# A change to a kernel

A Trainium2 kernel in raw Bass. Each change is traced through the code before it is run; then its result is given, and at the end why.

## The inputs

From the reference program:

~~~python
kernel_name = 'mk_dlrm_tower_d1_rec_r8_18cb6b'
~~~

The reference program's inputs, by name, type and shape:

~~~text
dense_ctx: float32 [2048, 16]
ids: int32 [2048, 32]
tbl_0: float32 [125000, 16]
tbl_1: float32 [12500, 16]
tbl_2: float32 [1000, 16]
tbl_3: float32 [1000, 16]
tbl_4: float32 [12500, 16]
tbl_5: float32 [1250, 16]
tbl_6: float32 [125000, 16]
tbl_7: float32 [12500, 16]
tbl_8: float32 [1000, 16]
tbl_9: float32 [1250, 16]
tbl_10: float32 [1250, 16]
tbl_11: float32 [1000, 16]
tbl_12: float32 [1250, 16]
tbl_13: float32 [1250, 16]
tbl_14: float32 [1250, 16]
tbl_15: float32 [125000, 16]
tbl_16: float32 [1000, 16]
tbl_17: float32 [125000, 16]
tbl_18: float32 [1250, 16]
tbl_19: float32 [12500, 16]
tbl_20: float32 [12500, 16]
tbl_21: float32 [1000, 16]
tbl_22: float32 [1000, 16]
tbl_23: float32 [12500, 16]
tbl_24: float32 [125000, 16]
tbl_25: float32 [12500, 16]
tbl_26: float32 [1250, 16]
tbl_27: float32 [1250, 16]
tbl_28: float32 [1000, 16]
tbl_29: float32 [125000, 16]
tbl_30: float32 [1000, 16]
tbl_31: float32 [12500, 16]
W_top1: float32 [208, 512]
b_top1: float32 [512]
W_top2: float32 [512, 256]
b_top2: float32 [256]
W_top3: float32 [256, 1]
L0_rec_W0: float32 [32, 32, 64]
L0_rec_W1: float32 [32, 64, 64]
L0_rec_W2: float32 [32, 64, 64]
~~~

## The kernel

This version passes the check below. Lines that stand in the diff are not repeated here, as marked.

~~~python
from contextlib import ExitStack
import concourse.bass as bass
# ... lines 3 to 9 stand in the diff
ALU = mybir.AluOpType
AXIS = mybir.AxisListType
B, M, D, K = 2048, 32, 16, 64
NB = 128
BT = B // NB
BLK = 512
BLOCKS = B * D // BLK
PAIRS = BLOCKS // 2
H1, H2, ND = 512, 256, 16
ST = 5
GT = 4
UNITS = BLOCKS * GT
OFF = 6
LAST = UNITS + OFF
# ... lines 24 to 32 stand in the diff
def pieces_at():
    at = {}
    for g, (first, tiles) in enumerate(GROUPS[:-1]):
        start = 16 * (first + tiles - 1) + 31
        for q in range(PIECES):
            if g < 3:
                at[start + 8 * (q // 2) + 2 * (q % 2), 2] = (g, q)
            else:
                at[start - 7 + q, 2] = (g, q)
    return at
PIECES_AT = pieces_at()
HALF = BLK // 2
def halved(layer, s):
    return (layer, s) in ((1, 0), (2, BLOCKS - 1))
def next_pair(n):
    return (n // 8 + 1, n % 8) if n // 8 + 1 < PAIRS else (None, None)
def tower(nc, dense_t, ids, tables, w_top1, b_top1, w_top2, b_top2, w_top3, w0_pairs, w0_all, w1, w2,
          sel_sums, identity, x0_rows, out):
    with ExitStack() as ctx:
        def sb(name, shape, dt=FP32):
            return ctx.enter_context(nc.sbuf_tensor(name, shape, dt))
        def pb(name, shape):
# ... lines 55 to 63 stand in the diff
        wt2 = sb("wt2", [128, H1 // 128, H2])
        wt3 = sb("wt3", [128, H2 // 128])
# ... lines 66 to 73 stand in the diff
        zin = sb("zin", [128, 6, BLK])
        x3f = sb("x3f", [128, 4, BLK])
        x3 = x3f[0:K, :, :]
        fields = x3f[96:128, 0:2, :]
        z12 = sb("z12", [128, 2, 4 * NB])
        z3d = sb("z3d", [K + ND + 1, 2, 4 * NB])
        h1 = sb("h1", [128, H1 // 128, 4 * NB])
# ... lines 81 to 89 stand in the diff
        at += K
# ... lines 91 to 119 stand in the diff
        s_kept = [sem(f"rows_kept{i}") for i in range(KEPT)]
        s_prod = {1: sem("prod1_ready"), 2: sem("prod2_ready")}
        s_done = {1: sem("unit1_done"), 2: sem("unit2_done")}
        s_x = {1: sem("x1_ready"), 2: sem("x2_ready")}
        s_xz = {1: sem("x1_taken"), 2: sem("x2_taken"), 3: sem("x3_taken")}
        s_zp = sem("z12_pair_added")
        s_zt = sem("z12_folding")
        s_z12 = sem("z12_ready")
        s_z3p = sem("z3_pair_added")
        s_z3t = sem("z3_folding")
        s_z3 = sem("z3_ready")
        s_z3l = sem("z3_last_folding")
# ... lines 132 to 137 stand in the diff
            sp.dma_start(idx[:, 0, :], ids[0:NB, :]).then_inc(s_ids0, 16)
            sp.dma_start(ident, identity).then_inc(s_const, 16)
            sp.dma_start(sums_raw, sel_sums).then_inc(s_const, 16)
            sp.dma_start(idx[:, 1:BT, :], ids[NB:B, :].rearrange("(t p) f -> p t f", p=NB)).then_inc(s_ids, 16)
            for l, w in ((1, w1), (2, w2)):
                for lo, r in ((0, 0), (32, 1), (64, 1), (96, 0)):
                    sp.dma_start(wk[l][lo:lo + 32, :, :],
                                 w.rearrange("(r t) h k -> r h t k", r=2)[r, lo % 64:lo % 64 + 32])\
                        .then_inc(s_w12, 16)
            sp.dma_start(wt_a[:, :], w_top1[0:2 * K, :]).then_inc(s_wtop, 16)
            sp.dma_start(wt_b[0:K + ND, :], w_top1[2 * K:3 * K + ND, :]).then_inc(s_wtop, 16)
            sp.dma_start(wt_b[K + ND:K + ND + 1, :], b_top1.rearrange("(a n) -> a n", a=1)).then_inc(s_wtop, 16)
            sp.dma_start(wt2[:, :, :], w_top2.rearrange("(k p) n -> p k n", p=128)).then_inc(s_wtop, 16)
            sp.dma_start(wt3[:, :], w_top3.rearrange("(k p) n -> p (k n)", p=128),
                         allow_slow_non_contiguous=True).then_inc(s_wtop, 16)
# ... lines 153 to 161 stand in the diff
                if n >= KEPT:
                    sp.wait_ge(s_prod[2], n - KEPT + 1)
                for r, lo, hi in PARTS:
                    row = 16 * r + GT * g
                    sp.dma_start(
                        kept[lo:hi, n % KEPT, :, :].rearrange("p a n -> p (a n)"),
                        x0_rows[s // 2, s % 2:s % 2 + 1, row:row + GT, :].rearrange("j m n -> j (m n)")
                        .to_broadcast([hi - lo, GT * BLK])).then_inc(s_kept[n % KEPT], 16)
            def store_y(g):
                first, tiles = GROUPS[g]
                if g < LAST_GROUP:
                    sp.wait_ge(s_taken, 7 * g + 7)
                    sp.dma_start(out.rearrange("(t p) one -> p (t one)", p=NB)[:, first:first + tiles],
                                 y[:, first:first + tiles], allow_slow_non_contiguous=True).then_inc(s_out, 16)
                else:
# ... lines 177 to 186 stand in the diff
                store_y(g)
            sp.wait_ge(s_out, 16 * len(GROUPS))
# ... lines 189 to 202 stand in the diff
                pool.wait_ge(s_xz[2], 2 * pair + 2)
                pool.tensor_tensor(zin[:, a, :], zin[:, a, :], zin[:, a + 1, :], ALU.add).then_inc(s_zp, 1)
            def z12_fold(t):
                a, b = 2 * (2 * t % 3), 2 * ((2 * t + 1) % 3)
                pool.wait_ge(s_zp, 2 * t + 2)
                pool.tensor_tensor(zin[:, a, :], zin[:, a, :], zin[:, b, :], ALU.add).then_inc(s_zt, 1)
                pool.wait_ge(s_zt, 2 * t + 1)
                pool.tensor_tensor(zin[:, a, 0:2 * NB], zin[:, a, 0:2 * NB], zin[:, a, 2 * NB:4 * NB],
                                   ALU.add).then_inc(s_zt, 1)
                pool.wait_ge(s_zt, 2 * t + 2)
                g = [i for i, (first, tiles) in enumerate(GROUPS) if first <= t < first + tiles][0]
                c = (t - GROUPS[g][0]) * NB
                if g >= 2:
                    pool.wait_ge(s_ev, 7 * (g - 2) + 4)
                pool.tensor_tensor(z12[:, g % 2, c:c + NB], zin[:, a, 0:NB], zin[:, a, NB:2 * NB],
                                   ALU.add).then_inc(s_z12, 1)
            def z3_pair(pair):
                a = 2 * (pair % 2)
                pool.wait_ge(s_xz[3], 2 * pair + 2)
                pool.tensor_tensor(x3[:, a, :], x3[:, a, :], x3[:, a + 1, :], ALU.add).then_inc(s_z3p, 1)
            def z3_last_but_one():
                pool.wait_ge(s_z3p, PAIRS - 1)
                pool.wait_ge(s_xz[3], BLOCKS - 1)
                pool.tensor_tensor(x3[:, 0, :], x3[:, 0, :], x3[:, 2, :], ALU.add).then_inc(s_z3t, 1)
                pool.wait_ge(s_z3t, 2 * BT - 1)
                pool.tensor_tensor(x3[:, 0, 0:2 * NB], x3[:, 0, 0:2 * NB], x3[:, 0, 2 * NB:4 * NB],
                                   ALU.add).then_inc(s_z3t, 1)
                pool.wait_ge(s_z3t, 2 * BT)
                pool.tensor_tensor(x3[:, 0, 0:NB], x3[:, 0, 0:NB], x3[:, 0, NB:2 * NB], ALU.add).then_inc(s_z3t, 1)
            def z3_fold(t):
                pool.wait_ge(s_z3p, 2 * t + 2)
                pool.tensor_tensor(x3[:, 0, :], x3[:, 0, :], x3[:, 2, :], ALU.add).then_inc(s_z3t, 1)
                pool.wait_ge(s_z3t, 2 * t + 1)
                pool.tensor_tensor(x3[:, 0, 0:2 * NB], x3[:, 0, 0:2 * NB], x3[:, 0, 2 * NB:4 * NB],
                                   ALU.add).then_inc(s_z3t, 1)
                pool.wait_ge(s_z3t, 2 * t + 2)
                g = [i for i, (first, tiles) in enumerate(GROUPS) if first <= t < first + tiles][0]
                c = (t - GROUPS[g][0]) * NB
                if g >= 2:
                    pool.wait_ge(s_ev, 7 * (g - 2) + 4)
                pool.tensor_tensor(z3d[0:K, g % 2, c:c + NB], x3[:, 0, 0:NB], x3[:, 0, NB:2 * NB],
                                   ALU.add).then_inc(s_z3, 1)
            pool.wait_ge(s_ids0, 16)
# ... lines 246 to 256 stand in the diff
                if s < BLOCKS and s % 4 == 3:
                    z12_fold(s // 4)
                if s > 0 and (s - 1) % 2 and s < BLOCKS:
# ... lines 260 to 265 stand in the diff
            act.dma_start(pairs_in, w0_pairs).then_inc(s_w0, 16)
            act.dma_start(all_in, w0_all).then_inc(s_w0, 16)
            def load_dense(g):
                first, tiles = GROUPS[g]
                if g >= 2:
# ... lines 271 to 300 stand in the diff
                if s:
                    act.wait_ge(s_prod[1], 4 * s)
# ... lines 303 to 308 stand in the diff
            def take_x2(s):
                act.wait_ge(s_done[1], 4 * s + 4)
                if s:
                    act.wait_ge(s_prod[2], 4 * s)
                if halved(1, s):
                    src = [(accs[64 * c:64 * c + 64, s % 2, 0:HALF], slice(HALF * c, HALF * c + HALF))
                           for c in range(2)]
                else:
                    src = [(accs[0:64, s % 2, :], slice(0, BLK))]
                for half in range(2):
                    for bank, cols in src:
                        last = nc.scalar.activation(xp[2][64 * half:64 * half + 64, cols], bank, ACT.Relu)
                last.then_inc(s_x[2], 1)
                if s >= 6:
                    act.wait_ge(s_z12, (s - 6) // 4 + 1)
                for bank, cols in src:
                    last = nc.scalar.activation(zin[64:128, s % 6, cols], bank, ACT.Relu)
                last.then_inc(s_xz[2], 1)
            def take_x3(s):
                act.wait_ge(s_done[2], 4 * s + 4)
                if s >= 4:
                    act.wait_ge(s_z3, s // 4)
                if halved(2, s):
                    for c in range(2):
                        last = nc.scalar.activation(x3[:, s % 4, HALF * c:HALF * c + HALF],
                                                    accs[64 * c:64 * c + 64, s % 2, 0:HALF], ACT.Relu)
                else:
                    last = nc.scalar.activation(x3[:, s % 4, :], accs[64:128, s % 2, :], ACT.Relu)
                last.then_inc(s_xz[3], 1)
            def take_event(g, e):
                first, tiles = GROUPS[g]
                n = tiles * NB
                act.wait_ge(s_ev, 7 * g + e + 1)
                if e < 4:
                    nc.scalar.activation(h1[:, e, 0:n], exch[:, 0:n], ACT.Relu).then_inc(s_taken, 1)
                elif e < 6:
                    nc.scalar.activation(h2[:, e - 4, 0:n], exch[:, 0:n], ACT.Relu,
                                         bias=bt2[:, e - 4:e - 3]).then_inc(s_taken, 1)
                else:
                    nc.scalar.copy(y[:, first:first + tiles], exch[:, 0:tiles]).then_inc(s_taken, 1)
                if e == 3 and g + 2 < len(GROUPS):
                    load_dense(g + 2)
            def take_last(e):
                act.wait_ge(s_ev, 7 * LAST_GROUP + e + 1)
                if e == 0:
                    nc.scalar.activation(h1[:, :, 0:NB], exch[:, :].rearrange("p (c n) -> p c n", n=NB),
                                         ACT.Relu).then_inc(s_taken, 1)
                elif e < 3:
                    nc.scalar.activation(h2[:, e - 1, 0:NB], wide[:, e - 1, 0:NB], ACT.Relu,
                                         bias=bt2[:, e - 1:e]).then_inc(s_taken, 1)
                else:
# ... lines 360 to 386 stand in the diff
                            take_event(g, min(q, 6))
                        elif q % 2:
                            take_event(g, 4 + (q - 4) // 2)
            take_x3(BLOCKS - 1)
            for e in range(4):
                take_last(e)
        @block.vector
# ... lines 394 to 400 stand in the diff
            nc.vector.tensor_reduce(wsum, all_in.rearrange("p m k -> p k m"), AXIS.X, ALU.add).then_inc(s_wadd, 1)
            dve.wait_ge(s_wadd, 2)
            nc.vector.tensor_scalar(u[:, :, :], twice, 0.5, None, ALU.mult).then_inc(s_wadd, 1)
# ... lines 404 to 414 stand in the diff
                                        ALU.add).then_inc(s_z3l, 1)
                dve.wait_ge(s_z3l, 1)
                nc.vector.tensor_tensor(x3[:, 3, 0:NB], x3[:, 3, 0:NB], x3[:, 3, NB:2 * NB],
                                        ALU.add).then_inc(s_z3l, 1)
                dve.wait_ge(s_z3l, 2)
                dve.wait_ge(s_z3t, 2 * BT + 1)
                g = LAST_GROUP
                dve.wait_ge(s_ev, 7 * (g - 2) + 4)
# ... lines 423 to 483 stand in the diff
                if i == 0:
                    pe.wait_ge(s_prod[layer], q + 1)
                if t == 0 and s >= 2:
                    pe.wait_ge(s_xz[layer + 1], s - 1)
                if t == 0 and (layer, s) in ((2, 0), (2, BLOCKS - 1)):
                    pe.wait_ge(s_xz[2], s + 1)
                if halved(layer, s):
                    for c in range(2):
                        last = mm(accs[64 * c:64 * c + 64, s % 2, 0:HALF], wk[layer][:, t, :],
                                  prod[layer][:, q % BUFS[layer], i, HALF * c:HALF * c + HALF],
                                  start=t == 0, stop=t == 15)
                else:
                    last = mm(accs[64 * (layer - 1):64 * layer, s % 2, :], wk[layer][:, t, :],
                              prod[layer][:, q % BUFS[layer], i, :], start=t == 0, stop=t == 15)
                if i == GT - 1:
                    last.then_inc(s_done[layer], 1)
            def h1_rows(g, q, at):
                n = GROUPS[g][1] * NB
                for src, w in ((z12[:, g % 2, 0:n], wt_a), (z3d[:, g % 2, 0:n], wt_b)):
                    for c in range(2):
                        col = 128 * q + 64 * c
                        last = mm(exch[64 * c:64 * c + 64, at:at + n], w[:, col:col + 64], src,
                                  start=w is wt_a, stop=w is wt_b)
                return last
            def h2_rows(g, j, bank, steps):
                n = GROUPS[g][1] * NB
                for k in steps:
                    for c in range(2):
                        col = 128 * j + 64 * c
                        last = mm(bank[64 * c:64 * c + 64, 0:n], wt2[:, k, col:col + 64], h1[:, k, 0:n],
                                  start=k == 0, stop=k == 3)
                return last
            def y_rows(g):
                for t in range(GROUPS[g][1]):
                    for k in range(2):
                        for c in range(2):
                            b = t * NB + 64 * c
                            last = mm(exch[64 * c:64 * c + 64, t:t + 1], h2[:, k, b:b + 64],
                                      wt3[:, k:k + 1], start=k == 0, stop=k == 1)
                return last
            def sums_ready(g):
                first, tiles = GROUPS[g]
                pe.wait_ge(s_dense[g % 2], 16 * (g // 2 + 1))
                pe.wait_ge(s_z12, first + tiles)
                pe.wait_ge(s_z3, first + tiles)
            def piece(g, q):
                if q < 4 or q % 2 == 0:
                    e = 7 * g + (q if q < 4 else q // 2 + 2)
                    if e:
                        pe.wait_ge(s_taken, e)
                if q == 0:
                    sums_ready(g)
                if q < 4:
                    h1_rows(g, q, 0).then_inc(s_ev, 1)
                elif q < 8:
                    last = h2_rows(g, (q - 4) // 2, exch, (0, 1) if q % 2 == 0 else (2, 3))
                    if q % 2:
                        last.then_inc(s_ev, 1)
# ... lines 542 to 569 stand in the diff
            pe.wait_ge(s_taken, 7 * g)
            sums_ready(g)
            for q in range(4):
                last = h1_rows(g, q, q * NB)
            last.then_inc(s_ev, 1)
            pe.wait_ge(s_taken, 7 * g + 1)
            for j in range(2):
                h2_rows(g, j, wide[:, j, :], range(4)).then_inc(s_ev, 1)
            pe.wait_ge(s_taken, 7 * g + 3)
            for k in range(2):
                last = mm(exch[0:1, 0:NB], wt3[:, k:k + 1], h2[:, k, 0:NB], start=k == 0, stop=k == 1)
            last.then_inc(s_ev, 1)
def kernel(**inputs):
    import numpy as _np
    import concourse.bacc as _bacc
    from concourse import mybir as _mybir
    from concourse.bass_utils import run_bass_kernel_spmd as _run
    nc = _bacc.Bacc("TRN2", target_bir_lowering=False, num_devices=1)
    arrays = {}
    def dram(name, a):
        a = _np.ascontiguousarray(a)
        arrays[f"in_{name}"] = a
        return nc.dram_tensor(f"in_{name}", a.shape, _mybir.dt.from_np(a.dtype), kind="ExternalInput").ap()
    args = {n: dram(n, inputs[n]) for n in inputs if n not in ("dense_ctx", "L0_rec_W0")}
# ... lines 594 to 609 stand in the diff
    out = nc.dram_tensor("out_0", (B, 1), FP32, kind="ExternalOutput").ap()
    tower(nc, dram("dense_t", dense_t), args["ids"], [args[f"tbl_{f}"] for f in range(M)],
          args["W_top1"], args["b_top1"], args["W_top2"], args["b_top2"], args["W_top3"],
          dram("w0_pairs", w0_pairs), dram("w0_all", w0_all), args["L0_rec_W1"], args["L0_rec_W2"],
          dram("sel_sums", sel_sums),
          dram("identity", _np.eye(128, dtype=_np.float32)), x0_rows, out)
    r = _run(nc, [arrays], core_ids=[0])
    return r.results[0]["out_0"]
~~~

## The check

Each version is built for the chip and then run in the instruction-level simulator with its race detector on. The run must end, and the outputs must be finite and agree with the reference within bounds. A version can fail by a data race, a semaphore race, a deadlock, NaN or inf, wrong values, a read of memory that it has not written, or a refusal by the build. The simulator fills memory that was never written with NaN and refuses most reads of bytes that still belong to an earlier tile.

## Change 1, to the kernel above

~~~diff
--- before.py
+++ after.py
@@ -3,7 +3,7 @@
 import numpy as np
 from concourse import mybir
 FP32 = mybir.dt.float32
-F32R = mybir.dt.float32r
+BF16 = mybir.dt.bfloat16
 I32 = mybir.dt.int32
 U32 = mybir.dt.uint32
 ACT = mybir.ActivationFunctionType
@@ -24,9 +24,21 @@
 KEPT = 10
 PARTS = [(1, 32, 96), (0, 0, 32), (0, 96, 128)]
 BUFS = {1: 3, 2: 2}
-TURN_AT = (0, 0)
-SUMS_AT = {(1, 0): 0, (1, 3): 1, (2, 2): 2, (3, 1): 3, (4, 0): 4}
-L0_AT = {(3, 0): 0, (3, 2): 1, (4, 1): 2, (4, 3): 3, (5, 1): 4}
+MADE = GT
+EARLY = 24
+WARM = 12
+TURN_AT = {1: (1, 3), 2: (3, 0)}
+SUMS_AT = {1: [(2, 1), (4, 0), (4, 3), (5, 1), (5, 3)], 2: [(3, 2), (4, 0), (4, 2), (5, 0), (5, 2)]}
+L0_AT = {1: [(4, 1), (4, 3), (5, 1), (5, 3), (6, 1)], 2: [(4, 1), (4, 3), (5, 1), (5, 3), (6, 1)]}
+X1_AT = {1: (6, 2), 2: (6, 2)}
+for later in range(3, PAIRS):
+    TURN_AT[later] = (0, 0)
+    SUMS_AT[later] = [(1, 0), (1, 3), (2, 2), (3, 1), (4, 0)]
+    L0_AT[later] = [(3, 0), (3, 2), (4, 1), (4, 3), (5, 1)]
+    X1_AT[later] = (6, 0)
+SPLIT_AT = {1: (9, 10), 2: (4, 5)}
+for later in range(3, BT):
+    SPLIT_AT[later] = (1, 4)
 PIECES = 9
 GROUPS = [(0, 4), (4, 4), (8, 4), (12, 3), (15, 1)]
 LAST_GROUP = len(GROUPS) - 1
@@ -55,9 +67,9 @@
             return ctx.enter_context(nc.psum_tensor(name, shape, FP32))
         def sem(name):
             return ctx.enter_context(nc.semaphore(name))
-        ident_r = sb("ident_r", [128, 128], F32R)
-        sums = sb("sums", [128, ST, 128], F32R)
-        u = sb("u", [128, ST, K])
+        ident_b = sb("ident_b", [128, 128], BF16)
+        sums = sb("sums", [128, ST, 128], BF16)
+        u = sb("u", [128, ST + 1, K])
         wk = {1: sb("w1s", [128, 16, K]), 2: sb("w2s", [128, 16, K])}
         wt_a = sb("wt_a", [128, H1])
         wt_b = sb("wt_b", [K + ND + 1, H1])
@@ -66,8 +78,9 @@
         bt2 = sb("bt2", [128, H2 // 128])
         idx = sb("idx", [128, BT, M], I32)
         emb = [sb(f"emb{i}", [128, M, D]) for i in range(2)]
-        parts = sb("parts", [128, D, 2, M], F32R)
-        x0 = [sb(f"x0_{i}", [128, BLK], F32R) for i in range(2)]
+        parts = sb("parts", [128, D, 4, M], BF16)
+        rest = sb("rest", [128, D, M])
+        x0 = [sb(f"x0_{i}", [128, 2, BLK], BF16) for i in range(2)]
         sq = [sb(f"sq{i}", [128, 2, BLK]) for i in range(2)]
         prod = {l: sb(f"prod{l}", [128, BUFS[l], GT, BLK]) for l in (1, 2)}
         kept = sb("kept", [128, KEPT, GT, BLK])
@@ -81,9 +94,10 @@
         h2 = sb("h2", [128, H2 // 128, 4 * NB])
         y = sb("y", [128, BT])
         y_last = sb("y_last", [1, NB])
+        rows = MADE * GT
         flat = prod[1][:, :, :, :].rearrange("p a b n -> p (a b n)")
-        pairs_in = flat[:, 0:2 * ST * K].rearrange("p (a t k) -> p a t k", a=2, t=ST)
-        at = 2 * ST * K
+        pairs_in = flat[:, 0:2 * (ST + 1) * K].rearrange("p (a t k) -> p a t k", a=2, t=ST + 1)
+        at = 2 * (ST + 1) * K
         all_in = flat[0:M, at:at + 2 * M * K].rearrange("p (m k) -> p m k", k=K)
         at += 2 * M * K
         wsum = flat[0:M, at:at + K]
@@ -91,29 +105,47 @@
         ident = flat[:, at:at + 128]
         flat = prod[2][:, :, :, :].rearrange("p a b n -> p (a b n)")
         sums_raw = flat[:, 0:ST * 128].rearrange("p (t c) -> p t c", c=128)
-        twice = flat[:, ST * 128:ST * 128 + ST * K].rearrange("p (t k) -> p t k", k=K)
-        xp = {1: pb("xp1", [128, BLK]), 2: pb("xp2", [128, BLK])}
+        twice = flat[:, ST * 128:ST * 128 + (ST + 1) * K].rearrange("p (t k) -> p t k", k=K)
+        pick = flat[:, 1024:1024 + rows * 64].bitcast(BF16).rearrange("p (b c) -> p b c", c=128)
+        xp1 = pb("xp1", [128, BLK])
         accs = pb("accs", [128, 2, BLK])
         acc0 = pb("acc0", [128, BLK])
         wide = pb("wide", [128, 2, BLK])
-        exch = pb("exch", [128, BLK])
+        xe = pb("xe", [128, 2, BLK])
+        xp = {1: xp1[:, :], 2: xe[:, 0, :]}
+        exch = xe[:, 1, :]
         s_ids0 = sem("ids_first_loaded")
         s_ids = sem("ids_loaded")
         s_const = sem("consts_loaded")
         s_w0 = sem("w0_loaded")
         s_w12 = sem("w12_loaded")
         s_wtop = sem("wtop_loaded")
+        s_early = sem("early_fields_gathered")
         s_gather = [sem(f"gathered{i}") for i in range(2)]
         s_sel = sem("selectors_ready")
         s_dense = [sem(f"dense_loaded{i}") for i in range(2)]
         s_wadd = sem("w0_added")
         s_u = sem("u_ready")
+        s_pick = sem("row_selectors_ready")
+        s_zero = sem("fourth_place_zero")
+        s_high0 = sem("first_high_ready")
+        s_rest0 = sem("first_rest_ready")
+        s_mid0 = sem("first_middle_ready")
+        s_low0 = sem("first_low_ready")
+        s_turn0 = sem("first_turned")
+        s_x0a = sem("first_block_turned_copied")
+        s_x0b = sem("second_block_turned_copied")
+        s_sum0 = sem("first_sums_ready")
+        s_sq0 = sem("first_squares_ready")
+        s_made = sem("row_made")
+        s_madea = sem("row_kept_by_act")
+        s_madeb = sem("row_kept_by_dve")
         s_high = sem("high_ready")
+        s_rest = sem("rest_ready")
+        s_mid = sem("middle_ready")
         s_low = sem("low_ready")
         s_wide = sem("wide_ready")
         s_took = sem("wide_taken")
-        s_high0 = sem("first_high_ready")
-        s_low0 = sem("first_low_ready")
         s_fields0 = sem("first_fields_copied")
         s_l0 = sem("l0_tile_done")
         s_stored = sem("fields_stored")
@@ -132,6 +164,13 @@
         s_ev = sem("event_ready")
         s_taken = sem("event_taken")
         s_out = sem("out_stored")
+        sum_banks = [wide, xe, accs, xe, accs]
+        row_banks = [wide[:, 0, :], wide[:, 1, :], xe[:, 0, :], xe[:, 1, :], accs[:, 1, :]]
+        by_dve = (1, 3)
+        early, late = slice(0, EARLY), slice(EARLY, M)
+        first_splits = [(slice(0, D), early), (slice(0, D // 2), late), (slice(D // 2, D), late)]
+        def act_rows(b):
+            return b - sum(r < b for r in by_dve)
         block = ctx.enter_context(nc.Block())
         @block.sync
         def _(sp):
@@ -153,9 +192,10 @@
             sp.dma_start(bt2[:, :], b_top2.rearrange("(k p) -> p k", p=128),
                          allow_slow_non_contiguous=True).then_inc(s_wtop, 16)
             def store_fields(p):
-                sp.wait_ge(s_took, 6 * p + 2)
                 if p == 0:
                     sp.wait_ge(s_fields0, 1)
+                else:
+                    sp.wait_ge(s_took, 6 * (p - 1) + 2)
                 sp.dma_start(x0_rows[p].rearrange("j m n -> m j n"), fields).then_inc(s_stored, 16)
             def keep_rows(n):
                 s, g = n // 4, n % 4
@@ -177,10 +217,10 @@
                     sp.wait_ge(s_taken, 7 * g + 4)
                     sp.dma_start(out.rearrange("b one -> one b")[:, first * NB:B], y_last[:, :]).then_inc(s_out, 16)
             store_fields(0)
-            for n in range(UNITS):
+            for n in range(MADE, UNITS):
                 if n == 8 or (n % 8 == 6 and 6 < n and n // 8 + 1 < PAIRS):
                     store_fields((n + 2) // 8)
-                if n % 8 == 0:
+                if n % 8 == 0 or n == MADE:
                     sp.wait_ge(s_stored, 16 * (n // 8 + 1))
                 keep_rows(n)
             for g in range(len(GROUPS)):
@@ -189,14 +229,25 @@
         @block.gpsimd
         def _(pool):
             def gather(t, lo, hi):
-                if lo == 0 and t >= 2:
-                    pool.wait_ge(s_high, t - 1)
-                    pool.wait_ge(s_low, t - 1)
+                if lo == 0 and t == 2:
+                    pool.wait_ge(s_high0, len(first_splits))
+                    pool.wait_ge(s_rest0, len(first_splits))
+                elif lo == 0 and t > 2:
+                    pool.wait_ge(s_high, t - 2)
+                    pool.wait_ge(s_rest, t - 2)
                 for m in range(lo, hi):
                     pool.indirect_dma_start(
                         emb[t % 2][:, m, :], None, tables[m],
                         bass.IndirectOffsetOnAxis(ap=idx[:, t, m:m + 1].bitcast(U32), axis=0)
-                    ).then_inc(s_gather[t % 2], 16)
+                    ).then_inc(s_early if t == 0 and m < EARLY else s_gather[t % 2], 16)
+            def split_rest(t):
+                pool.wait_ge(s_high, t)
+                pool.tensor_tensor(rest[:, :, :], emb[t % 2][:, :, :].rearrange("p m d -> p d m"),
+                                   parts[:, :, 0, :], ALU.subtract).then_inc(s_rest, 1)
+            def split_low(t):
+                pool.wait_ge(s_mid, t)
+                pool.tensor_tensor(parts[:, :, 2, :], rest[:, :, :], parts[:, :, 1, :],
+                                   ALU.subtract).then_inc(s_low, 1)
             def z12_pair(pair):
                 a = 2 * (pair % 3)
                 pool.wait_ge(s_xz[1], 2 * pair + 2)
@@ -246,11 +297,19 @@
             gather(0, 0, M)
             pool.wait_ge(s_ids, 16)
             gather(1, 0, M)
+            split_rest(1)
+            split_low(1)
+            gather(2, 0, M)
             for s in range(BLOCKS + 1):
+                if s == 4:
+                    split_rest(2)
+                    split_low(2)
+                if s % 4 == 0 and s > 4 and s // 4 + 1 < BT:
+                    split_rest(s // 4 + 1)
+                if s % 4 == 1 and s > 4 and s // 4 + 1 < BT:
+                    split_low(s // 4 + 1)
                 t, quarter = (s + 2) // 4, (s + 2) % 4
-                if t + 2 < BT:
-                    if s == 0:
-                        gather(2, 0, M // 2)
+                if s > 4 and t + 2 < BT:
                     gather(t + 2, quarter * M // 4, (quarter + 1) * M // 4)
                 if s < BLOCKS and s % 2:
                     z12_pair(s // 2)
@@ -260,6 +319,8 @@
                     z3_pair((s - 1) // 2)
                 if s > 0 and (s - 1) % 4 == 3 and s < BLOCKS:
                     z3_fold((s - 1) // 4)
+                if s == 4:
+                    gather(3, 0, 3 * M // 4)
             z3_last_but_one()
         @block.scalar
         def _(act):
@@ -271,30 +332,47 @@
                     act.wait_ge(s_ev, 7 * (g - 2) + 4)
                 act.dma_start(z3d[K:K + ND + 1, g % 2, 0:tiles * NB],
                               dense_t[:, first * NB:(first + tiles) * NB]).then_inc(s_dense[g % 2], 16)
-            def split_first_high():
-                act.wait_ge(s_gather[0], 16 * M)
-                for half, signal in ((slice(0, D // 2), s_high0), (slice(D // 2, D), s_high)):
-                    nc.scalar.copy(parts[:, half, 0, :], emb[0][:, :, half].rearrange("p m d -> p d m"))\
-                        .then_inc(signal, 1)
+            def split_first_high(k):
+                d, m = first_splits[k]
+                if k == 0:
+                    act.wait_ge(s_early, 16 * EARLY)
+                elif k == 1:
+                    act.wait_ge(s_gather[0], 16 * (M - EARLY))
+                nc.scalar.copy(parts[:, d, 0, m], emb[0][:, m, d].rearrange("p m d -> p d m")).then_inc(s_high0, 1)
+            def split_first_mid(k):
+                d, m = first_splits[k]
+                act.wait_ge(s_rest0, k + 1)
+                nc.scalar.copy(parts[:, d, 1, m], rest[:, d, m]).then_inc(s_mid0, 1)
+            def first_square(t):
+                if t >= 2:
+                    act.wait_ge(s_l0, t - 1)
+                act.wait_ge(s_sum0, t + 1)
+                n = 2 if t < ST - 1 else 1
+                nc.scalar.activation(sq[t % 2][:, 0:n, :], sum_banks[t][:, 0:n, :], ACT.Square).then_inc(s_sq0, 1)
+            def keep_made(b):
+                act.wait_ge(s_made, b + 1)
+                nc.scalar.copy(kept[:, b // GT, b % GT, :], row_banks[b % len(row_banks)]).then_inc(s_madea, 1)
             def split_high(t):
-                act.wait_ge(s_gather[t % 2], 16 * M * (t // 2 + 1))
+                tile0 = M - EARLY if t % 2 == 0 else M
+                act.wait_ge(s_gather[t % 2], 16 * (tile0 + M * (t // 2)))
                 nc.scalar.copy(parts[:, :, 0, :], emb[t % 2][:, :, :].rearrange("p m d -> p d m"))\
                     .then_inc(s_high, 1)
+            def split_mid(t):
+                act.wait_ge(s_rest, t)
+                nc.scalar.copy(parts[:, :, 1, :], rest[:, :, :]).then_inc(s_mid, 1)
             def take_x0(p):
-                act.wait_ge(s_wide, 6 * p + 1)
-                nc.scalar.copy(x0[p % 2][:, :], wide[:, 0, :]).then_inc(s_took, 1)
+                act.wait_ge(s_wide, 6 * (p - 1) + 1)
+                nc.scalar.copy(x0[p % 2][:, :, :], wide[:, :, :]).then_inc(s_took, 1)
             def square(p, t):
                 k = ST * p + t
                 if k >= 2:
                     act.wait_ge(s_l0, k - 1)
-                act.wait_ge(s_wide, 6 * p + 2 + t)
-                if t == 0 and p == 0:
-                    nc.scalar.copy(fields[:, 0, :], wide[0:M, 0, :])
-                    act.wait_ge(s_fields0, 1)
-                elif t == 0:
+                act.wait_ge(s_wide, 6 * (p - 1) + 2 + t)
+                if t == 0:
                     act.wait_ge(s_stored, 16 * p)
                     nc.scalar.copy(fields, wide[0:M, :, :])
-                nc.scalar.activation(sq[k % 2][:, :, :], wide[:, :, :], ACT.Square).then_inc(s_took, 1)
+                n = 2 if t < ST - 1 else 1
+                nc.scalar.activation(sq[k % 2][:, 0:n, :], wide[:, 0:n, :], ACT.Square).then_inc(s_took, 1)
             def take_x1(s):
                 j = s % 2
                 act.wait_ge(s_l0, ST * (s // 2 + 1))
@@ -303,6 +381,9 @@
                 src = acc0[64 * j:64 * j + 64, :]
                 nc.scalar.activation(xp[1][0:64, :], src, ACT.Relu)
                 nc.scalar.activation(xp[1][64:128, :], src, ACT.Relu).then_inc(s_x[1], 1)
+                if s == 0:
+                    for b in range(GT, rows):
+                        keep_made(b)
                 if s >= 6:
                     act.wait_ge(s_z12, (s - 6) // 4 + 1)
                 nc.scalar.activation(zin[0:64, s % 6, :], src, ACT.Relu).then_inc(s_xz[1], 1)
@@ -360,27 +441,41 @@
                     nc.scalar.copy(y_last[:, :], exch[0:1, 0:NB]).then_inc(s_taken, 1)
             load_dense(0)
             load_dense(1)
-            split_first_high()
-            take_x0(0)
+            split_first_high(0)
+            split_first_mid(0)
+            split_first_high(1)
+            split_first_high(2)
+            split_first_mid(1)
+            split_first_mid(2)
+            act.wait_ge(s_turn0, 1)
+            nc.scalar.copy(x0[0][:, 0, :], wide[:, 0, :]).then_inc(s_x0a, 1)
             for t in range(ST):
-                square(0, t)
+                first_square(t)
+            for b in range(GT):
+                if b not in by_dve:
+                    keep_made(b)
             take_x1(0)
             act.wait_ge(s_wtop, 16 * 6)
             for n in range(LAST):
                 p, o = next_pair(n)
                 for i in range(GT):
-                    if n % 16 == 4 and i == 1 and n // 16 + 1 < BT:
-                        split_high(n // 16 + 1)
+                    t = n // 16 + 1
+                    if i == 1 and t < BT and n % 16 == SPLIT_AT[t][0]:
+                        split_high(t)
+                    if i == 1 and t < BT and n % 16 == SPLIT_AT[t][1]:
+                        split_mid(t)
                     if n % 4 == (OFF - 1) % 4 and i == 0 and 0 <= n - OFF + 1 < UNITS:
                         take_x2((n - OFF + 1) // 4)
                     if n % 4 == (OFF + 4) % 4 and i == 0 and n >= OFF + 4:
                         take_x3((n - OFF - 4) // 4)
-                    if p and (o, i) == TURN_AT:
+                    if p and (o, i) == TURN_AT[p]:
                         take_x0(p)
-                    if p and (o, i) in SUMS_AT:
-                        square(p, SUMS_AT[o, i])
-                    if n % 4 == 2 and i == 0 and n + 2 < UNITS:
+                    if p and (o, i) in SUMS_AT[p]:
+                        square(p, SUMS_AT[p].index((o, i)))
+                    if n % 8 == 2 and i == 0:
                         take_x1((n + 2) // 4)
+                    if p and (o, i) == X1_AT[p]:
+                        take_x1(2 * p)
                     if (n, i) in PIECES_AT:
                         g, q = PIECES_AT[n, i]
                         if q < 4 or q == 8:
@@ -394,7 +489,13 @@
         def _(dve):
             dve.wait_ge(s_const, 16 * 2)
             nc.vector.tensor_copy(sums[:, :, :], sums_raw).then_inc(s_sel, 1)
-            nc.vector.tensor_copy(ident_r[:, :], ident).then_inc(s_sel, 1)
+            nc.vector.tensor_copy(ident_b[:, :], ident).then_inc(s_sel, 1)
+            dve.wait_ge(s_sel, 1)
+            for c in range(2):
+                field = sums[:, ST - 1, M + 16 * c:M + 16 * c + 2 * rows].rearrange("p (a b) -> p b a", a=2)
+                nc.vector.tensor_copy(pick[:, :, 64 * c:64 * c + 64].rearrange("p b (a q) -> p b a q", a=2),
+                                      field.unsqueeze(3).to_broadcast([128, rows, 2, 32])).then_inc(s_pick, 1)
+            nc.vector.memset(parts[:, :, 3, :], 0.0).then_inc(s_zero, 1)
             dve.wait_ge(s_w0, 16 * 2)
             nc.vector.tensor_tensor(twice, pairs_in[:, 0, :, :], pairs_in[:, 1, :, :], ALU.add)\
                 .then_inc(s_wadd, 1)
@@ -404,11 +505,20 @@
             dve.wait_ge(s_wadd, 3)
             nc.vector.scalar_tensor_tensor(u[0:M, 0, :], wsum, -0.5, twice[0:M, 0, :], ALU.mult, ALU.add)\
                 .then_inc(s_u, 1)
-            def split_first_low():
-                for half, ready, signal in ((slice(0, D // 2), s_high0, s_low0), (slice(D // 2, D), s_high, s_low)):
-                    dve.wait_ge(ready, 1)
-                    nc.vector.tensor_tensor(parts[:, half, 1, :], emb[0][:, :, half].rearrange("p m d -> p d m"),
-                                            parts[:, half, 0, :].bitcast(FP32), ALU.subtract).then_inc(signal, 1)
+            def split_first_rest(k):
+                d, m = first_splits[k]
+                dve.wait_ge(s_high0, k + 1)
+                nc.vector.tensor_tensor(rest[:, d, m], emb[0][:, m, d].rearrange("p m d -> p d m"),
+                                        parts[:, d, 0, m], ALU.subtract).then_inc(s_rest0, 1)
+            def split_first_low(k):
+                d, m = first_splits[k]
+                dve.wait_ge(s_mid0, k + 1)
+                nc.vector.tensor_tensor(parts[:, d, 2, m], rest[:, d, m], parts[:, d, 1, m],
+                                        ALU.subtract).then_inc(s_low0, 1)
+            def keep_made(b):
+                dve.wait_ge(s_made, b + 1)
+                nc.vector.tensor_copy(kept[:, b // GT, b % GT, :], row_banks[b % len(row_banks)])\
+                    .then_inc(s_madeb, 1)
             def z3_last():
                 dve.wait_ge(s_xz[3], BLOCKS)
                 nc.vector.tensor_tensor(x3[:, 3, 0:2 * NB], x3[:, 3, 0:2 * NB], x3[:, 3, 2 * NB:4 * NB],
@@ -423,61 +533,114 @@
                 dve.wait_ge(s_z3, BT - 1)
                 nc.vector.tensor_tensor(z3d[0:K, g % 2, 0:NB], x3[:, 3, 0:NB], x3[:, 0, 0:NB],
                                         ALU.add).then_inc(s_z3, 1)
-            def split_low(t):
-                dve.wait_ge(s_high, t + 1)
-                nc.vector.tensor_tensor(parts[:, :, 1, :], emb[t % 2][:, :, :].rearrange("p m d -> p d m"),
-                                        parts[:, :, 0, :].bitcast(FP32), ALU.subtract).then_inc(s_low, 1)
             def products(layer, q):
                 if q % 4 == 0:
                     dve.wait_ge(s_x[layer], q // 4 + 1)
                 if layer == 1:
-                    dve.wait_ge(s_kept[q % KEPT], 48 * (q // KEPT + 1))
+                    if q < MADE:
+                        dve.wait_ge(s_madea, act_rows(GT * (q + 1)))
+                        dve.wait_ge(s_madeb, len(by_dve))
+                    else:
+                        loads = q // KEPT + (q % KEPT >= MADE)
+                        dve.wait_ge(s_kept[q % KEPT], 48 * loads)
                 if q >= BUFS[layer]:
                     dve.wait_ge(s_done[layer], q - BUFS[layer] + 1)
                 nc.vector.tensor_tensor(prod[layer][:, q % BUFS[layer], :, :], kept[:, q % KEPT, :, :],
                                         xp[layer][:, :].unsqueeze(1).to_broadcast([128, GT, BLK]),
                                         ALU.mult).then_inc(s_prod[layer], 1)
-            split_first_low()
-            dve.wait_ge(s_wide, 2)
-            nc.vector.tensor_copy(fields[:, 1, :], wide[0:M, 1, :]).then_inc(s_fields0, 1)
+            split_first_rest(0)
+            split_first_low(0)
+            split_first_rest(1)
+            split_first_rest(2)
+            split_first_low(1)
+            split_first_low(2)
+            dve.wait_ge(s_turn0, 2)
+            nc.vector.tensor_copy(x0[0][:, 1, :], wide[:, 1, :]).then_inc(s_x0b, 1)
+            dve.wait_ge(s_sq0, 1)
+            nc.vector.tensor_copy(fields, wide[0:M, :, :]).then_inc(s_fields0, 1)
+            for b in by_dve:
+                keep_made(b)
             for n in range(LAST):
                 if n < UNITS:
                     products(1, n)
                 if n >= OFF:
                     products(2, n - OFF)
-                if n % 16 == 6 and n // 16 + 1 < BT:
-                    split_low(n // 16 + 1)
             z3_last()
         @block.tensor
         def _(pe):
             mm = nc.tensor.matmul
+            def turn_block(p, j):
+                for i in range(4):
+                    d = 8 * (p % 2) + 2 * i + j
+                    for c in range(2):
+                        last = mm(wide[64 * c:64 * c + 64, j, i * NB:(i + 1) * NB],
+                                  parts[:, d, 2 * c:2 * c + 2, :].rearrange("p a m -> p (a m)"), ident_b[:, :],
+                                  start=True, stop=True)
+                return last
             def turn(p):
-                if p == 0:
-                    pe.wait_ge(s_low0, 1)
-                else:
-                    pe.wait_ge(s_low, p // 2 + 1)
-                    pe.wait_ge(s_took, 6 * p)
-                for i in range(4):
-                    d = 8 * (p % 2) + 2 * i
-                    last = mm(wide[:, 0, i * NB:(i + 1) * NB],
-                              parts[:, d:d + 2, :, :].rearrange("p j a m -> p (j a m)"), ident_r[:, :],
+                if p == 1:
+                    pe.wait_ge(s_low0, 3)
+                    pe.wait_ge(s_madea, act_rows(rows))
+                else:
+                    pe.wait_ge(s_low, p // 2)
+                    pe.wait_ge(s_took, 6 * (p - 1))
+                turn_block(p, 0)
+                turn_block(p, 1).then_inc(s_wide, 1)
+            def sum_block(p, t, j, bank):
+                for c in range(2):
+                    last = mm(bank[64 * c:64 * c + 64, :], sums[:, t, 64 * c:64 * c + 64], x0[p % 2][:, j, :],
                               start=True, stop=True)
-                last.then_inc(s_wide, 1)
+                return last
+            def sum_last(p, bank):
+                for j in range(2):
+                    last = mm(bank[64 * j:64 * j + 64, :], sums[:, ST - 1, 0:64], x0[p % 2][:, j, :],
+                              start=True, stop=True)
+                return last
             def sum_fields(p, t):
-                pe.wait_ge(s_took, 6 * p + 1 + t)
-                for j in range(2):
-                    last = mm(wide[:, j, :], sums[64 * j:64 * j + 64, t, :], x0[p % 2][64 * j:64 * j + 64, :],
-                              start=True, stop=True)
+                pe.wait_ge(s_took, 6 * (p - 1) + 1 + t)
+                if t < ST - 1:
+                    sum_block(p, t, 0, wide[:, 0, :])
+                    last = sum_block(p, t, 1, wide[:, 1, :])
+                else:
+                    last = sum_last(p, wide[:, 0, :])
                 last.then_inc(s_wide, 1)
             def l0_tile(p, t):
                 k = ST * p + t
-                pe.wait_ge(s_took, 6 * p + 2 + t)
+                if p == 0:
+                    pe.wait_ge(s_sq0, t + 1)
+                else:
+                    pe.wait_ge(s_took, 6 * (p - 1) + 2 + t)
                 if t == 0 and p:
                     pe.wait_ge(s_xz[1], 2 * p)
                 for j in range(2):
-                    last = mm(acc0[64 * j:64 * j + 64, :], u[:, t, :], sq[k % 2][:, j, :],
-                              start=t == 0, stop=t == ST - 1)
+                    w, squares = (u[:, t, :], sq[k % 2][:, j, :]) if t < ST - 1 else \
+                        (u[:, t + j, :], sq[k % 2][:, 0, :])
+                    last = mm(acc0[64 * j:64 * j + 64, :], w, squares, start=t == 0, stop=t == ST - 1)
                 last.then_inc(s_l0, 1)
+            def first_sums(t):
+                if t == 0:
+                    pe.wait_ge(s_x0a, 1)
+                elif t >= 3:
+                    pe.wait_ge(s_sq0, t - 1)
+                if t < ST - 1:
+                    sum_block(0, t, 0, sum_banks[t][:, 0, :])
+                    if t == 0:
+                        pe.wait_ge(s_x0b, 1)
+                    last = sum_block(0, t, 1, sum_banks[t][:, 1, :])
+                else:
+                    last = sum_last(0, sum_banks[t][:, 0, :])
+                last.then_inc(s_sum0, 1)
+            def make_row(b):
+                r = b - len(row_banks)
+                if r >= 0 and r in by_dve:
+                    pe.wait_ge(s_madeb, by_dve.index(r) + 1)
+                elif r >= 0:
+                    pe.wait_ge(s_madea, act_rows(r + 1))
+                bank = row_banks[b % len(row_banks)]
+                for c in range(2):
+                    last = mm(bank[64 * c:64 * c + 64, :], pick[:, b, 64 * c:64 * c + 64], x0[0][:, 0, :],
+                              start=True, stop=True)
+                last.then_inc(s_made, 1)
             def contract(layer, q, i):
                 t = GT * (q % 4) + i
                 s = q // 4
@@ -542,28 +705,53 @@
                 else:
                     y_rows(g).then_inc(s_ev, 1)
             pe.wait_ge(s_sel, 2)
-            turn(0)
+            pe.wait_ge(s_pick, 2)
+            pe.wait_ge(s_zero, 1)
             pe.wait_ge(s_u, 1)
-            for t in range(ST):
-                sum_fields(0, t)
-                if t:
-                    l0_tile(0, t - 1)
-            l0_tile(0, ST - 1)
+            pe.wait_ge(s_early, 16 * EARLY)
+            for k in range(WARM):
+                for c in range(2):
+                    mm(acc0[64 * c:64 * c + 64, 0:(ST + 1) * K], u[:, 0, :],
+                       u[:, :, :].rearrange("p t k -> p (t k)"), start=True, stop=True)
+            pe.wait_ge(s_low0, 2)
+            for j in range(2):
+                turn_block(0, j).then_inc(s_turn0, 1)
+            for t in range(3):
+                first_sums(t)
+            l0_tile(0, 0)
+            first_sums(3)
+            l0_tile(0, 1)
+            first_sums(4)
+            l0_tile(0, 2)
+            pe.wait_ge(s_fields0, 1)
+            pe.wait_ge(s_sq0, 4)
+            for b in range(GT):
+                make_row(b)
+            l0_tile(0, 3)
+            l0_tile(0, 4)
+            for b in range(GT, 9):
+                make_row(b)
             pe.wait_ge(s_w12, 16 * 8)
             pe.wait_ge(s_wtop, 16 * 6)
             for n in range(LAST):
                 p, o = next_pair(n)
+                if n == 0:
+                    for b in range(9, 12):
+                        make_row(b)
+                elif n == 1:
+                    for b in range(12, rows):
+                        make_row(b)
                 for i in range(GT):
                     if n < UNITS:
                         contract(1, n, i)
                     if n >= OFF:
                         contract(2, n - OFF, i)
-                    if p and (o, i) == TURN_AT:
+                    if p and (o, i) == TURN_AT[p]:
                         turn(p)
-                    if p and (o, i) in SUMS_AT:
-                        sum_fields(p, SUMS_AT[o, i])
-                    if p and (o, i) in L0_AT:
-                        l0_tile(p, L0_AT[o, i])
+                    if p and (o, i) in SUMS_AT[p]:
+                        sum_fields(p, SUMS_AT[p].index((o, i)))
+                    if p and (o, i) in L0_AT[p]:
+                        l0_tile(p, L0_AT[p].index((o, i)))
                     if (n, i) in PIECES_AT:
                         piece(*PIECES_AT[n, i])
             g = LAST_GROUP
@@ -594,16 +782,16 @@
     p = _np.arange(128)[:, None, None]
     t = _np.arange(ST)[None, :, None]
     q = _np.arange(128)[None, None, :]
-    shift = 4 * t + q // M
-    sel_sums = (((p % M == q % M) | (p % M == (q % M + shift) % M)) & (shift <= M // 2)).astype(_np.float32)
+    shift = _np.where(4 * t + q // M <= M // 2, 4 * t + q // M, 0)
+    sel_sums = (((p % M == q % M) | (p % M == (q % M + shift) % M)) & (p < 3 * M)).astype(_np.float32)
     w0 = _np.asarray(inputs["L0_rec_W0"])
-    w0_pairs = _np.zeros((128, 2, ST, K), _np.float32)
+    w0_pairs = _np.zeros((128, 2, ST + 1, K), _np.float32)
     for s in range(M // 2 + 1):
         for a in range(M):
-            row, tile = s % 4 * M + a, s // 4
-            w0_pairs[row, 0, tile] = w0[a, (a + s) % M]
-            if s < M // 2:
-                w0_pairs[row, 1, tile] = w0[(a + s) % M, a]
+            for row, tile in ((s % 4 * M + a, s // 4), (64 + a, ST))[:1 + (s // 4 == ST - 1)]:
+                w0_pairs[row, 0, tile] = w0[a, (a + s) % M]
+                if s < M // 2:
+                    w0_pairs[row, 1, tile] = w0[(a + s) % M, a]
     w0_all = _np.concatenate([w0, w0.transpose(1, 0, 2)], axis=1)
     dense_t = _np.concatenate([_np.asarray(inputs["dense_ctx"]).T, _np.ones((1, B), _np.float32)])
     x0_rows = nc.dram_tensor("x0_rows", (PAIRS, 2, M, BLK), FP32, kind="Internal").ap()
~~~

### Trace

1. Hunks in order.
- Imports and constants: F32R becomes BF16; new MADE=4, EARLY=24, WARM=12; per-pair TURN_AT, SUMS_AT, L0_AT, X1_AT and per-tile SPLIT_AT.
- SBUF: `ident_b`, `sums`, `parts` [128,16,4,32] and `x0` in BF16; `u` with ST+1 tiles; new `rest`; `pick` inside `prod2`.
- PSUM: `xp1`, `accs`, `acc0`, `wide`, `xe`; semaphores for the first tile, made rows, rest and middle.
- SP: `store_fields` waits shifted by one pair; rows kept from n=4.
- Pool: `split_rest`, `split_low`, new gather schedule.
- ACT: first splits, `first_square`, `keep_made`, `split_high`, `split_mid`.
- DVE: `pick`, memset of place 3, first rest/low, `keep_made`; `split_low` removed.
- PE: warm matmuls, `turn_block`, `make_row`, `first_sums`.
- Host: `sel_sums` masked to p<96, `w0_pairs` with a sixth tile.

2. PSUM count: 1 (`xp1`) + 2 (`accs`) + 1 (`acc0`) + 2 (`wide`) + 2 (`xe`) = 8 banks, which is the whole of it. It fits.

3. Aliases in `prod2`: `sums_raw` 0:640, `twice` 640:1024, `pick` 1024:2048, since rows*64 = 1024. `products(2, 0)` overwrites floats 0:2048. Is `pick` still being read? That write waits s_x[2]≥1, set in `take_x2(0)` after s_done[1]≥4, and that is PE's n=3, behind the last `make_row` at n=1. The Trainium skill says matmuls complete in program order, so this closes. In `prod1`, 768+4096+64 places `ident` at 4928:5056, inside 6144.

4. Does `pick` select the right rows? The source is tile 4, columns 32..63 for c=0 and 48..79 for c=1, where shift>16 is set to 0. Partitions 0..31 get field b, 32..95 get b+16, 96..127 get b. PARTS puts r=1 on 32..96. They agree. The mask p<96 sums the three bf16 parts, which hold about 24 bits.

5. Bank reuse at the start. `make_row(0)` writes `wide` bank 0; readers are the x0 copy (s_x0a), square 0 and `fields` (s_fields0≥1, s_sq0≥4). `make_row(2)` uses `xe` bank 0, last read by square 3, covered by s_sq0≥4. `make_row(4)` uses `accs` bank 1, last read by square 2. `contract(1,0,0)` uses `accs` bank 0, read by square 4; `l0_tile(0,4)` has waited s_sq0≥5. Made-row waits: b=5 needs s_madea 1; b=6 needs s_madeb 1; b=9 needs act_rows(5)=3, given inside `take_x1(0)` after s_l0=5, which PE reached before row 4. No cycle.

6. Kept counts: q=4 waits 48*1 on slot 4; q=10 waits 48*(1+0) on slot 0, whose first DMA is n=10; q=14 waits 96. They match. `turn(1)` at n=1 waits s_madea 14, all ACT rows of 16; DVE's rows 1 and 3 were awaited by rows 6 and 8.

7. Tile 1: `split_high(1)` is at ACT n=9, after `take_x0(1)` at n=1 waited for `turn(1)`, so the old `parts` readers are done, and DVE's reads of `rest` are covered through s_low0≥3. Pool's `split_low(1)` ends after `split_mid(1)` at ACT n=10. `turn(2)` is at n=11, i=0 with s_low≥1. Is there a deadlock? ACT n=10 needs s_l0≥10 (PE n=6) and s_prod[1]≥12 for `take_x1(3)`, and of layer 1's units that needs s_done[1]≥9. None waits on `turn(2)`. Closed.

8. Gather counts: even tiles t≥2 wait 16*(8+32*(t//2)); t=2 gives 640. emb[0] is overwritten after s_high0≥3 and s_rest0≥3. `gather(3,0,24)` waits s_high≥1, s_rest≥1; at s=5, (s+2)//4=1 with quarter 3 gathers 24..31. Complete.

9. Pool's loop over s, split calls by hand.
- s=4: `split_rest(2)`, `split_low(2)`.
- s=5: the condition `if s % 4 == 1 and s > 4 and s // 4 + 1 < BT:` holds, and s//4+1 = 2. `split_low(2)` is issued a second time.
- s=8: `split_rest(3)`; s=9: `split_low(3)`.
Does anything suppress the second call at s=5? The `rest` line uses s%4==0 with s>4, so it starts at 8, but the `low` line starts at 5. Nothing suppresses it.

10. What the duplicate touches. It waits only `pool.wait_ge(s_mid, t)` with t=2, already met, then writes `parts[:, :, 2, :]` and increments s_low. The reader is `turn(4)`: TURN_AT[4]=(0,0), pair 4, n=24, with `pe.wait_ge(s_low, p // 2)` = 2. s_low is 1 after tile 1 and 2 after the call at s=4, so PE may read `parts[:, d, 2:4, :]` as soon as the first call ends.

11. Can other waits order the second write against that read? Between the two calls Pool does `z3_pair(1)` (s_xz[3]≥4, ACT's `take_x3(3)` at n=22), `z3_fold(0)`, and `gather(3,0,24)` (s_high≥1, s_rest≥1). ACT n=22 comes before `take_x0(4)` at n=24, so none of these says `turn(4)` has finished. PE's waits before `turn(4)` (s_took 18, s_low 2, products) do not require the second write either. The same holds for `turn(5)` at n=32: its s_low wait is again 2, and Pool's write has no wait for s_wide. A Pool write and PE reads of the same `parts` bytes are unordered. The rewritten value is the same if inputs stand, but the access is still a race.

12. The extra increment also shifts the count. After s=5 s_low is 3, so `turn(6)` at n=40 with s_low≥3 passes without tile 3's low part (Pool s=9). PE can then read place 2 of tile 3 before or while Pool writes it. Every later tile is one early. A stale low part would be a small value error; the missing order is again a data race. All s_low increments come from Pool in order, so this is a miscount, not increments of competing sources.

13. Remaining places: `turn(3)` at n=16 precedes `split_high(2)` at n=20 through `take_x0(3)`. `take_x1(6)` at n=22 needs s_z12≥1 from Pool s=3, before `split_rest(2)`, so no cycle. Operands of `tensor_tensor` mix fp32 and bf16 in SBUF, and Pool touches no PSUM.

14. Weighing: the first fault met is the second `split_low(2)` at s=5 against `turn(4)`, unordered on any schedule. The early release of `turn(6)` follows. No deadlock or NaN source was found. The forecast is a data race on `parts`.

Verdict before the run: it fails with a data race (chance of passing: 4 in 100).

### Result

The version failed with a data race.

~~~text
RaceCondition: Single-core race (core 0)
WRITE(parts) without proper synchronization with prior op READ(parts) which is PE instruction #420, but this WRITE is only synchronized with PE instructions through #400.
Prior Instruction I-6904 :  PE Matmult out=[dt.float32@wide_set+65536:[[1024, 64], [1, 128]]] in=[dt.bfloat16@ident_b_set:[[128, 128], [1, 128]], dt.bfloat16@parts_set+64:[[2048, 128], [1, 64]]] start_tensor_calc=True stop_tensor_calc=True tile_size=(128, 64) tile_position=(0, 64) 
Current Instruction I-1578 :  PL TensorTensor wait:S[middle_ready]>=2 out=[dt.bfloat16@parts_set+64:[[2048, 128], [128, 16], [1, 32]]] in=[dt.float32@rest_set:[[512, 128], [1, 512]], dt.bfloat16@parts_set+32:[[2048, 128], [128, 16], [1, 32]]] op=AluOpType.subtract  update:S[low_ready]++1
~~~

## Trying a fix

Steps 9 to 11 found it: the Pool write I-1578, waiting `middle_ready` 2, is the second `split_low(2)`; PE #420 is in `turn(4)`. Its loop guard must start after s=5. The ACT guard `n % 8 == 2` likewise lost its bound, so `take_x1(65)` would hang.

~~~diff
--- before.py
+++ after.py
@@ -307,5 +307,5 @@
                 if s % 4 == 0 and s > 4 and s // 4 + 1 < BT:
                     split_rest(s // 4 + 1)
-                if s % 4 == 1 and s > 4 and s // 4 + 1 < BT:
+                if s % 4 == 1 and s > 5 and s // 4 + 1 < BT:
                     split_low(s // 4 + 1)
                 t, quarter = (s + 2) // 4, (s + 2) % 4
@@ -473,5 +473,5 @@
                     if p and (o, i) in SUMS_AT[p]:
                         square(p, SUMS_AT[p].index((o, i)))
-                    if n % 8 == 2 and i == 0:
+                    if n % 8 == 2 and i == 0 and n < UNITS:
                         take_x1((n + 2) // 4)
                     if p and (o, i) == X1_AT[p]:
~~~

Each tile from 1 to 15 now gets one `split_low`, so `turn(6)` again waits for tile 3, and later writes follow the earlier turn through `s_mid`. At n=258, `take_x1(65)` would need `s_l0` at 165 of 160; the bound keeps n=250, block 63, as the last call. Pool at s=8 and s=9 needs ACT n=33 and 36, which wait on nothing later. The remaining risk is a later fault that the race hid. Chance of passing: 88 in 100.

The patched version passed the check.

The run confirms that both hunks together pass; it was not made on a chip, and the bound `n < UNITS` was not tested alone. `s > 5` cures the race by removing the repeated write and its increment. It adds no wait and gives up no part of the change or overlap. Starting both per-tile guards at s=8 in the Pool loop would mend the same place.

## Why change 1 failed

The rule, from the race message and the code: each rewrite of a place in `parts` needs a wait behind every earlier reader. Before the change one DVE `split_low(t)` for each tile after the first waited on `s_high`, which ACT raised after `take_x0` had waited for the last turn of the earlier tile.

On a chip the duplicate alone rewrites equal values, but the surplus count lets `turn(6)` pass `s_low` ≥ 3 before tile 3's low part. The call of `take_x1(65)` would hang ACT (not run alone).

The trace in hindsight. The forecast of a data race was right. Step 9 decided it by running the loop at s=5; steps 10 and 11 named the reader and the lack of order, and the result bears them out.

Step 14's "No deadlock or NaN source was found" overlooks one: the printed `take_x1` condition reaches n=258, where the call would hang. Step 1 left that altered condition out of its list, and no later step tested its upper end.

Step 12's early release of `turn(6)` follows from the code but was not run; the patched version has neither it nor the hang.

To carry over. When per-tile calls are moved out of a loop for the first tiles, list the tile index each remaining condition yields on its first and last trips: a repeated call repeats its write and its increment, and a dropped upper bound can add a call that waits for a count that never comes.
